# A change to a kernel

A Trainium2 kernel in raw Bass. Each change is traced through the code before it is run; then its result is given, and at the end why.

## The inputs

From the reference program:

~~~python
kernel_name = 'mk_gnn_ffn_d1_gnn_r8_2a9615'
~~~

The reference program's inputs, by name, type and shape:

~~~text
x: float32 [1250, 1024]
src: int32 [20000]
dst: int32 [20000]
edge_type_8: int32 [20000]
L0_gnn_weight: float32 [8, 1024, 1024]
L0_gnn_root: float32 [1024, 1024]
L0_gnn_bias: float32 [1024]
L0_gnn_w_gate: float32 [2048, 1024]
L0_gnn_b_gate: float32 [1024]
L0_ffn_weight: float32 [1024, 1024]
L0_ffn_gamma: float32 [1024]
L0_ffn_beta: float32 [1024]
~~~

## The kernel

This version passes the check below. Parts that the changes do not touch are left out, as marked.

~~~python
import contextlib
from contextlib import ExitStack
import concourse.bass as bass
from concourse import mybir
F32, F32R = mybir.dt.float32, mybir.dt.float32r
F16, BF16, I32 = mybir.dt.float16, mybir.dt.bfloat16, mybir.dt.int32
ALU = mybir.AluOpType
ACT = mybir.ActivationFunctionType
AX = mybir.AxisListType
P = 128
N, D, R, E = 1250, 1024, 8, 20000
TP = 125
NT = N // TP
KT = D // P
H = 512
NH = D // H
EC = E // TP
PAIRS = (E + NT * (2 * P - 1)) // (2 * P)
CH = 2 * PAIRS
AHEAD = 4
GS = 2 * AHEAD
CHX = CH + GS
STG = 4
NB = 5
LN_EPS = 1e-5
MAGIC = 1.5 * 2.0 ** 23
assert PAIRS % AHEAD == 0 and EC % NB == 0
def build(nc, x, src, dst, etype, wall, bias, bgate, wffn, gamma, beta, out):
    ctx = ExitStack()
    with ctx:
        def sb(name, shape, dt):
            return ctx.enter_context(nc.sbuf_tensor(name, shape, dt))
        def sem(name):
            return ctx.enter_context(nc.semaphore(name))
        y_dram = [nc.dram_tensor(f"y_dram{j}", [R * N, H], F32, kind="Internal").ap() for j in range(NH)]
        rz_dram = nc.dram_tensor("rz_dram", [2 * NH * N, H], F32, kind="Internal").ap()
        agg_dram = nc.dram_tensor("agg_dram", [N, H], F32, kind="Internal").ap()
        inv_dram = nc.dram_tensor("inv_dram", [P * NT * R, 1], F32, kind="Internal").ap()
        tern_dram = nc.dram_tensor("tern_dram", [KT * P, D], BF16, kind="Internal").ap()
        y2_dram = nc.dram_tensor("y2_dram", [N, D], F32, kind="Internal").ap()
        xn_dram = nc.dram_tensor("xn_dram", [N, D], F32, kind="Internal").ap()
        xt_hi = sb("xt_hi", [P, KT, N], F32R)
        xt_lo = sb("xt_lo", [P, KT, N], F32R)
        w_hi = sb("w_hi", [P, 2, KT, H], F32R)
        w_lo = sb("w_lo", [P, 2, KT, H], F32R)
        w_stage = sb("w_stage", [P, STG, H], F32)
# ... lines 47 to 51 left out
        evict = sb("evict", [P, 2, H], F32)
        extra = sb("extra", [P, 2 * D], F32)
# ... lines 54 to 61 left out
        mv = sb("mv", [P, NT, 2], F32)
# ... lines 63 to 65 left out
        def bank(name):
            return ctx.enter_context(nc.psum_tensor(name, [P, H], F32))
# ... lines 68 to 74 left out
        MB = len(mb)
        big = agg[:, :, :].rearrange("p t c -> p (t c)")
        gbig = gath[:, :, :].rearrange("p s c -> p (s c)")
        T = [big[:, i * D:(i + 1) * D] for i in range(5)]
        G = [gbig[:, i * D:(i + 1) * D] for i in range(3)]
        EV = evict[:, :, :].rearrange("p s c -> p (s c)")
        X0, X1 = extra[:, 0:D], extra[:, D:2 * D]
        gslot = [gath[:, i, :] for i in range(6)] + [extra[:, i * H:(i + 1) * H] for i in range(2)]
        U_left = [extra[:, D + i * H:D + (i + 1) * H] for i in range(2)]
        s_const = sem("s_const")
        s_x = [sem(f"s_x{t}") for t in range(NT)]
        s_dve = sem("s_dve")
        xl_ready = sem("xl_ready")
        tr_ready = sem("tr_ready")
        tr_hi = sem("tr_hi")
        tr_lo = sem("tr_lo")
        sd_ready = sem("sd_ready")
        sd_done = sem("sd_done")
# ... lines 93 to 102 left out
        part_in = sem("part_in")
        part_out = sem("part_out")
        w_landed = [sem(f"w_landed{i}") for i in range(STG)]
        w_hi_done = sem("w_hi_done")
        w_lo_done = sem("w_lo_done")
        y_ready = sem("y_ready")
        y_free = sem("y_free")
        y_stored = [sem("y_stored0"), sem("y_stored1")]
        oh_ready = sem("oh_ready")
# ... lines 112 to 125 left out
        agg_added = sem("agg_added")
        root_added = sem("root_added")
        ul_in = sem("ul_in")
        s_bg = sem("s_bg")
        up_in = sem("up_in")
        ur_out = sem("ur_out")
        w_kept = sem("w_kept")
        u_summed = sem("u_summed")
        a_in = [sem("a_in0"), sem("a_in1")]
        x_in = [sem("x_in0"), sem("x_in1")]
        z_in = [sem("z_in0"), sem("z_in1")]
# ... lines 137 to 172 left out
        OHW = NB * (P + 2 * CH + CH + TP + 3 + NT * R)
        def batch_slot(s):
            at, res = s * OHW, []
            for w in (P, 2 * CH, CH, TP + 3, NT * R):
                res.append(big16[:, at:at + NB * w].rearrange("p (c w) -> p c w", c=NB))
                at += NB * w
            return res
# ... lines 180 to 183 left out
        WS = w_stage[:, :, :].rearrange("p s c -> p (s c)")
        A = [G[0], G[1]]
# ... lines 186 to 188 left out
        Xn = [WS[:, 0:D], WS[:, D:2 * D]]
        Xe = [Xn[0], Xn[1], Xx[0]]
        Ze = [Zz[0], Zz[1], Xx[1]]
        E_ORDER = [NT - 2, NT - 1] + list(range(NT - 2))
        exb, evb = extra[:, :].bitcast(BF16), EV.bitcast(BF16)
        Qb = [exb[:, 0:D], exb[:, D:2 * D], exb[:, 2 * D:3 * D]]
        qT = [q[:, 0:KT * TP].rearrange("p (k n) -> p k n", k=KT) for q in (exb[:, 3 * D:4 * D], evb[:, 0:D])]
        XA = T + G + [X0, X1]
        TR_BEFORE = [(0, 1), (2,), (3, 4), (5, 6, 7), (8, 9)] + [()] * 5
        LN_GROUPS = ((0, 3), (3, NT))
        cntt, capt, base, delta_t, cap_i, tmp10 = (sm[:, 10 * i:10 * i + 10] for i in range(6))
        smc = lambda i: sm[:, 60 + i:61 + i]
        nmean = amax
# ... lines 202 to 208 left out
        rows = lambda ap, t: ap[t * TP:(t + 1) * TP, :]
        rz_v = rz_dram.rearrange("(u n) c -> n u c", u=2 * NH)
# ... lines 211 to 215 left out
        LOOPS = (
# ... lines 217 to 221 left out
        ROOT_R = 17
        def stored(u):
            return (u - 1 if isinstance(u, int) and u > ROOT_R else u) * NT
        def loop(eng, iters):
            return eng.Fori(0, iters) if iters > 1 else contextlib.nullcontext(0)
        def sorts(n, s, m):
            return n == 2 and s * NT + m < EC // NB // 2
        block = ctx.enter_context(nc.Block())
        def with_pairs(n, s, m):
            pairs = LOOPS[n][3]
            if pairs is None:
                return []
            at = sum(pairs[:s * NT + m])
            return range(at, at + pairs[s * NT + m])
        def with_chunks(n, s, m):
            pairs = with_pairs(n, s, m)
            if not pairs:
                return []
            first, last = 2 * pairs[0], 2 * (pairs[-1] + 1)
            if LOOPS[n][4] == 1:
                if len(pairs) == 2:
                    first -= 1
                elif last < 2 * sum(LOOPS[n][3]):
                    last -= 1
            return range(first, last)
        def places(count):
            return PLACES.get(count, [KT - 1 - (count - 1 - q) * 6 // count for q in range(count)])
        PLACES = {5: (2, 3, 5, 6, 7)}
        def before(n):
            return sum(lp[1] * sum(lp[3]) for lp in LOOPS[:n] if lp[3] and lp[4] == LOOPS[n][4])
        def lo_half(dve, n0, t):
            for h in range(2):
                dve.wait_ge(tr_hi, n0 + h + 1)
                dst3 = (xt_lo[:, 4 * h:4 * h + 4, t * TP:(t + 1) * TP])
                hi3 = f(xt_hi[:, 4 * h:4 * h + 4, t * TP:(t + 1) * TP])
                dve.tensor_tensor(dst3, tb[h][:, 0:4 * TP].rearrange("p (k n) -> p k n", k=4), hi3,
                                  ALU.subtract).then_inc(tr_lo, 1)
        @block.sync
        def _(sp):
            def load_w(g, k):
                sp.dma_start(w_stage[:, k % STG, :], wall[g * P:(g + 1) * P, :]).then_inc(w_landed[k % STG], 16)
            for t in range(3):
                sp.dma_start(XA[t][0:TP, :], rows(x, t)).then_inc(s_x[t], 16)
                load_w(t, t)
            load_w(3, 3)
            for t in range(3, NT):
                sp.dma_start(XA[t][0:TP, :], rows(x, t)).then_inc(s_x[t], 16)
                if t < 3 + KT - STG:
                    k = t - 3 + STG
                    sp.wait_ge(w_lo_done, k - STG + 1)
                    load_w(k, k)
            for n, (first, iters, units, _, half) in enumerate(LOOPS):
                table, t0 = ((y_dram[0], 0), (y_dram[1], 8), (rz_dram, 16))[0 if first < 8 else 1 if first < 16 else 2]
                with loop(sp, iters) as i:
                    for s in range(units):
                        u = i * units + (first + s)
                        for m in range(NT):
                            if m < KT:
                                sp.wait_ge(w_lo_done, u * KT + (KT + m - STG + 1))
                                sp.dma_start(w_stage[:, m % STG, :], wall[bass.ds(u * (KT * P) + (KT + m) * P, P), :]
                                             ).then_inc(w_landed[m % STG], 16)
                            if n == 0 and s == 0 and m == 5:
                                sp.wait_ge(tr_lo, 2 * NT)
                                for a, t in ((src, ei[0]), (dst, ei[1]), (etype, ex[11].bitcast(I32))):
                                    sp.dma_start(t, a.rearrange("(p c) -> p c", p=TP)).then_inc(s_edges, 16)
                            if (n, s) != (4, 1):
                                sp.wait_ge(y_free, stored(u) + (m + 3))
                                sp.dma_start(table[bass.ds(i * (units * N) + ((first - t0 + s) * N + m * TP), TP), :],
                                             evict[0:TP, m % 2, :]).then_inc(y_stored[m % 2], 16)
                            if (n, s, m) == (5, 0, 4):
                                sp.wait_ge(u_summed, 16)
                                for t in range(2):
                                    sp.dma_start(U_left[t][0:TP, :], rz_dram[t * TP:(t + 1) * TP, :]).then_inc(ul_in, 16)
                            if (n, s, m) == (5, 1, 8):
                                sp.wait_ge(agg_added, 2 * PAIRS + MB)
                                sp.dma_start(rz_dram[N:2 * N, :].rearrange("(t p) c -> p t c", p=TP), agg[0:TP, :, :]
                                             ).then_inc(ur_out, 16)
                            if n == 1 and s == 1 and m < KT:
                                sp.wait_ge(tern_c, m + 1)
                                sp.dma_start(tern_dram[m * P:(m + 1) * P, :], tern_out[m % 2]
                                             ).then_inc(tern_st[m % 2], 16)
            for k in range(KT):
                sp.wait_ge(w_lo_done, 21 * KT + k - STG + 1)
                load_w(21 * KT + k, k)
            def load_u(t):
                sp.dma_start(A[t % 2][0:TP, :].rearrange("p (u c) -> p u c", u=2), rz_v[t * TP:(t + 1) * TP, 0:2, :]
                             ).then_inc(a_in[t % 2], 16)
            sp.wait_ge(ur_out, 16)
            sp.wait_ge(w_lo_done, 22 * KT)
            for t in (2, 3):
                sp.dma_start(Xn[t % 2][0:TP, :].rearrange("p (u c) -> p u c", u=2), rz_v[t * TP:(t + 1) * TP, 0:2, :]
                             ).then_inc(up_in, 16)
            for t in range(NT + 2):
                s = t % 2
                if t < NT:
# ... lines 317 to 320 left out
                    elif t == 1:
                        sp.wait_ge(th_done, 2)
                        sp.wait_ge(tr_ready, 2 * NT + 4)
                    sp.dma_start(Xx[s][0:TP, :], rows(x, t)).then_inc(x_in[s], 16)
                if 2 <= t < NT:
                    sp.wait_ge(y2_ready, 2 * (t - 1))
                    sp.dma_start(rows(y2_dram, t - 2), Zz[s][0:TP, :]).then_inc(y2_out[s], 16)
                    sp.wait_ge(y2_out[s], 16 * (t // 2))
                    sp.wait_ge(n_ready, t - 1)
# ... lines 330 to 332 left out
                if 2 <= t < NT:
                    sp.wait_ge(xn_ready, t - 1)
                    sp.dma_start(rows(xn_dram, t - 2), Xn[s][0:TP, :]).then_inc(xn_out[s], 16)
            def load_y(v):
                if v >= 3:
                    sp.wait_ge(o_out[v % 3], 16 * (v // 3))
                sp.dma_start(Ze[v % 3][0:TP, :], rows(y2_dram, E_ORDER[v])).then_inc(ze_in[v % 3], 16)
            ternary = tern_dram.rearrange("(o p) c -> p o c", p=P)
            sp.wait_ge(base_ready, NT)
# ... lines 342 to 344 left out
            for q in range(2):
                sp.wait_ge(y2_out[q], 16 * (NT // 2 - 1))
                sp.wait_ge(xn_out[q], 16 * (NT // 2 - 1))
            sp.dma_start(Xe[2][0:TP, :], rows(xn_dram, E_ORDER[2])).then_inc(xe_in[2], 16)
            sp.dma_start(tern_w[0].rearrange("p o k c -> p o (k c)"), ternary[:, 0:4, :]).then_inc(s_tern, 16)
            load_y(2)
            for v in range(NT):
                sp.wait_ge(f_done, 2 * (v + 1))
                sp.dma_start(rows(out, E_ORDER[v]), Ze[v % 3][0:TP, :]).then_inc(o_out[v % 3], 16)
                if v + 3 < NT:
                    load_y(v + 3)
# ... lines 356 to 358 left out
        def _(pe):
            def transpose_tile(src_tile, n0):
                for h in range(2):
                    if n0 + h >= 2:
                        pe.wait_ge(tr_lo, n0 + h - 1)
                    for q in range(4):
                        ins = pe.transpose(tb[h][:, q * TP:(q + 1) * TP],
                                           src_tile[0:TP, (4 * h + q) * P:(4 * h + q + 1) * P], ident[0:TP, 0:TP])
                    ins.then_inc(tr_ready, 1)
            def transpose_u(t):
                for h, part in enumerate((U_left[t][0:TP, :], agg[0:TP, t, :])):
                    pe.wait_ge(tr_lo, 2 * NT + 2 * t + h - 1)
                    for q in range(4):
                        ins = pe.transpose(tb[h][:, q * TP:(q + 1) * TP], part[:, q * P:(q + 1) * P], ident[0:TP, 0:TP])
                    ins.then_inc(tr_ready, 1)
            def ranks():
                w2 = 2 * EC
                pe.wait_ge(s_const, 7)
                pe.wait_ge(oh_tile, 1)
                for q in range(NT // 2):
                    for n, tri, m in ((2 * q, ones_b, P), (2 * q + 1, low_tri, TP)):
                        if n >= 2:
                            pe.wait_ge(rank_used, n - 1)
                        pe.matmul(ab[n % 2][0:m, 0:w2], tri[:, 0:m], oh_t[:, q * w2:(q + 1) * w2], start=True, stop=True
                                  ).then_inc(rank_ready, 1)
            def chunk(c, e, pair, b):
                pe.wait_ge(msg_lo_done, c + 1)
                if e == 0:
                    pe.wait_ge(agg_added, pair + 1)
                pe.matmul(mb[b][0:TP, :], onehot[:, e, 0:TP], msg_hi[:, e, :], start=e == 0, stop=False)
                pe.matmul(mb[b][0:TP, :], onehot[:, e, 0:TP], msg_lo[:, e, :], start=False, stop=e == 1
                          ).then_inc(agg_mm, 1)
            def sort_batch(b, s):
                ohl, rhs, _, ohlow, oh80 = batches[s]
                pe.wait_ge(oh_ready, b + 1)
                for c in range(NB):
                    end = c == NB - 1
                    pe.matmul(perm_b[:, 0:2 * CH], ohl[:, c, :], rhs[:, c, :], start=False, stop=end, skip_group_check=True)
                    ins = pe.matmul(cnt_b[0:TP, 0:NT * R], ohlow[:, c, 0:TP], oh80[:, c, :], start=False, stop=end,
                                    skip_group_check=True)
                ins.then_inc(oh_used, 1)
            def products(bank_j, s, k, m):
                xh, xl = xt_hi[:, k, m * TP:(m + 1) * TP], xt_lo[:, k, m * TP:(m + 1) * TP]
                o = bank_j[0:TP, :]
                pe.matmul(o, xh, w_hi[:, s, k, :], start=k == 0, stop=False)
                pe.matmul(o, xh, w_lo[:, s, k, :], start=False, stop=False)
                return pe.matmul(o, xl, w_hi[:, s, k, :], start=False, stop=k == KT - 1)
            pe.wait_ge(s_const, 5)
            for n, (first, iters, units, pairs, half) in enumerate(LOOPS):
                with loop(pe, iters) as i:
                    for s in range(units):
                        for m in range(NT):
                            u = i * units + (first + s)
                            if n == 0 and s == 0:
                                for t in TR_BEFORE[m]:
                                    pe.wait_ge(xl_ready, t + 1)
                                    transpose_tile(XA[t], 2 * t)
                                pe.wait_ge(tr_lo, 2 * (m + 1))
                            todo = [(i * (2 * sum(pairs)) + (2 * before(n) + c + half * CH), c % 2,
                                     i * sum(pairs) + (before(n) + c // 2 + half * PAIRS), (before(n) + c // 2) % MB)
                                    for c in with_chunks(n, s, m)]
                            if (n, s) == (4, 1) and m >= 2:
                                pe.wait_ge(root_added, m - 1)
                            elif (n, s) == (5, 0) and m < 2:
                                pe.wait_ge(root_added, NT - 1 + m)
                            else:
                                pe.wait_ge(y_free, stored(u) + (m + 1))
                            gaps = {}
                            for q in range(len(todo)):
                                gaps.setdefault(places(len(todo))[q], []).append(todo[q])
                            for k in range(KT):
                                if m == 0:
                                    pe.wait_ge(w_lo_done, u * KT + (k + 1))
                                ins = products(yb[m % 2], s % 2, k, m)
                                if k == KT - 1:
                                    ins.then_inc(y_ready, 1)
                                for c in gaps.get(k, []):
                                    chunk(*c)
                            if n == 0 and (s, m) == (0, NT - 1):
                                ranks()
                            if n == 1 and s == 1 and m < KT:
                                pe.wait_ge(tern_ready, m + 1)
                                if m >= 2:
# ... lines 442 to 450 left out
                            if sorts(n, s, m):
                                sort_batch(i * (EC // NB // 2) + (s * NT + m), m % 2)
                            if (n, s) == (5, 1) and m in (7, 8):
                                pe.wait_ge(ul_in, 32)
                                pe.wait_ge(agg_added, 2 * PAIRS + MB)
                                transpose_u(m - 7)
            def gate(t, j):
                pe.wait_ge(tr_lo, 2 * NT + 2 * (t + 1))
                if t >= 2:
                    pe.wait_ge(gate_taken, 2 * (t - 2) + j + 1)
                for k in range(KT):
                    if t == 0:
                        pe.wait_ge(w_lo_done, (20 + j) * KT + k + 1)
                    ins = products(gb[t % 2][j], j, k, t)
                ins.then_inc(gate_ready[j], 1)
            def transpose_a(t):
                if t < 4:
                    pe.wait_ge(up_in, 32)
                else:
                    pe.wait_ge(a_in[t % 2], 16 * (t // 2))
                transpose_tile((Xn if t < 4 else A)[t % 2], 2 * NT + 2 * t)
            pe.wait_ge(y_free, stored(20) + 2)
            for t, j in ((0, 0), (1, 0), (0, 1), (1, 1)):
                gate(t, j)
            transpose_a(2)
            transpose_a(3)
            for t in range(2, NT):
                gate(t, 0)
                if 2 < t < NT - 1:
                    transpose_a(t + 1)
                gate(t, 1)
            def transpose_q(t):
                pe.wait_ge(q_ready, t + 1)
                if t >= 2:
                    pe.wait_ge(qt_done, t - 1)
                else:
                    pe.wait_ge(tr_lo, 4 * NT)
                tbb = tb[t % 2][:, :].bitcast(BF16)
                for k in range(KT):
                    ins = pe.transpose(tbb[:, k * P:k * P + TP], Qb[t % 3][0:TP, k * P:(k + 1) * P], ident_b[0:TP, 0:TP])
                ins.then_inc(qt_ready, 1)
# ... lines 492 to 507 left out
        def _(act):
            def tr_half(n, t, h):
                act.wait_ge(tr_ready, n + 1)
                act.activation(xt_hi[:, 4 * h:4 * h + 4, t * TP:(t + 1) * TP],
                               tb[h][:, 0:4 * TP].rearrange("p (k n) -> p k n", k=4), ACT.Copy).then_inc(tr_hi, 1)
            def w_split_hi(landed, s, k):
                act.wait_ge(w_landed[k % STG], landed)
                act.activation(w_hi[:, s, k, :], w_stage[:, k % STG, :], ACT.Copy).then_inc(w_hi_done, 1)
            act.sem_inc(y_free, 2)
            for k in range(KT // 2):
                w_split_hi(16, 0, k)
            def sqrt_group(g):
                t0, t1 = LN_GROUPS[g]
                act.wait_ge(sd_ready, g + 1)
                act.activation(mv[0:TP, t0:t1, 1], mv[0:TP, t0:t1, 1], ACT.Sqrt).then_inc(sd_done, 1)
            sqrt_group(0)
            for k in range(KT // 2, KT):
                w_split_hi(32, 0, k)
            for n, (first, iters, units, pairs, half) in enumerate(LOOPS):
                with loop(act, iters) as i:
                    for s in range(units):
                        u = i * units + (first + s)
                        for m in range(NT):
                            if n == 0 and s == 0 and m < NT // 2:
                                for t in TR_BEFORE[m]:
                                    for h in range(2):
                                        tr_half(2 * t + h, t, h)
                                if m == 0:
                                    sqrt_group(1)
                            def next_weights():
                                if 1 <= m <= KT:
                                    k = m - 1
                                    if k == 0 and first + s > 0:
                                        act.wait_ge(y_ready, u * NT)
                                    w_split_hi(u * 32 + 16 * (2 + k // STG + 1), (s + 1) % 2, k)
                            if not with_pairs(n, s, m):
                                next_weights()
                            for p in with_pairs(n, s, m):
                                q = before(n) + p
                                for e in range(2):
# ... lines 548 to 555 left out
                                    act.wait_ge(agg_mm, i * (2 * sum(pairs)) + (2 * q + e + half * CH + 1))
                                    act.activation(msg_hi[:, e, :], gslot[s6], ACT.Copy, scale=scale).then_inc(msg_hi_done, 1)
                                if p == with_pairs(n, s, m)[0]:
                                    next_weights()
                            if (n, s) != (4, 1):
                                act.wait_ge(y_ready, u * NT + (m + 1))
                                if n > 0 or s > 0 or m > 1:
                                    act.wait_ge(y_stored[m % 2], stored(u) * 8 + 16 * (m // 2))
                                act.activation(evict[0:TP, m % 2, :], yb[m % 2][0:TP, :], ACT.Copy).then_inc(y_free, 1)
                            if (n, s) == (5, 1) and m in (7, 8):
                                for h in range(2):
                                    tr_half(2 * NT + 2 * (m - 7) + h, m - 7, h)
                            if n == 1 and s == 1 and m < KT:
                                act.wait_ge(tern_t, m + 1)
                                if m >= 2:
                                    act.wait_ge(tern_st[m % 2], 16 * (m // 2))
                                act.activation(tern_out[m % 2], tb[m % 2][:, :].bitcast(BF16), ACT.Copy
                                               ).then_inc(tern_c, 1)
            act.wait_ge(y_ready, 20 * NT)
            for k in range(KT):
                w_split_hi(16 * (21 * 2 + k // STG + 1), 1, k)
            def tanh(t):
                s = t % 2
                if t >= 2:
                    act.wait_ge(y2_ready, 2 * (t - 1))
                    act.wait_ge(a_in[s], 16 * (t // 2))
                    act.activation(Rr[s][0:TP, :], A[s][0:TP, :], ACT.Tanh).then_inc(th_done, 1)
                else:
                    act.wait_ge(ur_out, 16)
                    for h, part in enumerate((U_left[t][0:TP, :], agg[0:TP, t, :])):
                        ins = act.activation(Rr[s][0:TP, h * H:(h + 1) * H], part, ACT.Tanh)
                    ins.then_inc(th_done, 1)
                act.wait_ge(th_done, t + 1)
                act.wait_ge(x_in[s], 16 * (t // 2 + 1))
                act.wait_ge(s_nm, 1)
                act.activation(A[s][0:TP, :], Xx[s][0:TP, :], ACT.Identity, bias=nmean[0:TP, t:t + 1],
                               scale=mv[0:TP, t, 1:2]).then_inc(xl2_ready, 1)
            for t in range(2):
                tanh(t)
            for t in (2, 3):
                for h in range(2):
                    tr_half(2 * NT + 2 * t + h, t, h)
            for t in range(NT):
                act.wait_ge(sd_ready, t + 3)
                act.activation(sm[0:TP, 0:1], sm[0:TP, 0:1], ACT.Sqrt).then_inc(sd_done, 1)
                if t + 2 < NT:
                    if t >= 2:
                        for h in range(2):
                            tr_half(2 * NT + 2 * (t + 2) + h, t + 2, h)
                    tanh(t + 2)
            for t in range(NT):
# ... lines 607 to 609 left out
                act.activation(qT[t % 2], tb[t % 2][:, :].bitcast(BF16).rearrange("p (k n) -> p k n", k=KT)[:, :, 0:TP],
                               ACT.Copy).then_inc(qt_done, 1)
                if t + 3 < NT:
                    act.wait_ge(q_ready, t + 1)
                    act.dma_start(Xe[t % 3][0:TP, :], rows(xn_dram, E_ORDER[t + 3])).then_inc(xe_in[t % 3], 16)
        @block.vector
        def _(dve):
            steps = [0]
            def done(ins):
                steps[0] += 1
                ins.then_inc(s_dve, 1)
                dve.wait_ge(s_dve, steps[0])
            dve.sem_inc(agg_added, MB)
            def row_stats(tile, mean_var, wait=True):
                for h in range(2):
                    done(dve.bn_stats(stats[0:TP, h, :], tile[:, h * H:(h + 1) * H]))
                done(dve.bn_aggr(mean_var, stats[0:TP, 0:2, :].rearrange("p a b -> p (a b)")))
            def normalise(t):
                dve.tensor_scalar(XA[t][0:TP, :], XA[t][0:TP, :], mv[0:TP, t, 0:1], mv[0:TP, t, 1:2], ALU.subtract, ALU.mult
                                  ).then_inc(xl_ready, 1)
            for g, (t0, t1) in enumerate(LN_GROUPS):
                for t in range(t0, t1):
                    dve.wait_ge(s_x[t], 16)
                    row_stats(XA[t][0:TP, :], mv[0:TP, t, :])
                dve.tensor_scalar(mv[0:TP, t0:t1, 1], mv[0:TP, t0:t1, 1], LN_EPS, None, ALU.add).then_inc(sd_ready, 1)
                dve.wait_ge(sd_done, g + 1)
                done(dve.reciprocal(mv[0:TP, t0:t1, 1], mv[0:TP, t0:t1, 1]))
                for t in range(t0, t1):
                    normalise(t)
                if g == 0:
                    for t in range(2):
                        lo_half(dve, 2 * t, t)
            for t in range(2, NT):
                lo_half(dve, 2 * t, t)
            dve.wait_ge(s_edges, 48)
            done(dve.tensor_copy(srcf, ei[0]))
            done(dve.tensor_copy(dstf, ei[1]))
            done(dve.tensor_scalar(tile_a, dstf, float(TP), None, ALU.is_ge))
# ... lines 648 to 714 left out
            for o in range(KT):
                dve.wait_ge(s_wf[o % 2], 16 * (KT // 2 + o // 2 + 1))
                w = T[o % 2]
                done(dve.tensor_scalar(G2b, w, nthr, None, ALU.is_lt))
                dve.scalar_tensor_tensor(tern_v[o], w, thr, G2b, ALU.is_gt, ALU.subtract).then_inc(tern_ready, 1)
                dve.wait_ge(tern_ready, o + 1)
                done(dve.scalar_tensor_tensor(G2b, w, 1.0, tern_v[o], ALU.mult, ALU.mult, accum_out=asum[:, o:o + 1]))
# ... lines 722 to 729 left out
            def bc(ap, w):
                return ap.unsqueeze(2).to_broadcast([TP, NB, w])
            def io(w):
                return iota[0:TP, 0:w].unsqueeze(1).to_broadcast([TP, NB, w])
# ... lines 734 to 766 left out
            def split(c, at, half):
                e, s6, n = at % 2, at % GS, c + half * CH
                factor = w_slot[:, s6, :] if half == 0 else w_all[:, bass.ds(c, 1)]
                dve.wait_ge(agg_mm, n + 1)
                dve.tensor_scalar(onehot[:, e, 0:TP], iota[:, 0:TP], low_s[:, bass.ds(c, 1)], None, ALU.is_equal)
                dve.wait_ge(msg_hi_done, n + 1)
                dve.scalar_tensor_tensor(msg_lo[:, e, :], gslot[s6], factor, f(msg_hi[:, e, :]),
                                         ALU.mult, ALU.subtract).then_inc(msg_lo_done, 1)
                if half == 0:
                    dve.tensor_copy(w_all[:, bass.ds(c, 1)], w_slot[:, s6, :]).then_inc(w_kept, 1)
            def add(p, at, half):
                v = dve.value_load(tile_i[0:1, bass.ds(p, 1)], min_val=0, max_val=NT - 1)
                dve.wait_ge(agg_mm, 2 * p + (2 * half * PAIRS + 4))
                dve.wait_ge(agg_added, p + (half * PAIRS + MB))
                acc = agg[0:TP, bass.ds(v, 1), :]
                dve.tensor_tensor(acc, acc, mb[at % MB][0:TP, :].unsqueeze(1), ALU.add).then_inc(agg_added, 1)
            def edges(first, last, half):
                def step(p, at):
                    for e in range(2):
                        split(2 * p + (2 + e), 2 * at + 2 + e, half)
                    add(p, at, half)
# ... lines 788 to 821 left out
            for t in range(NT):
# ... lines 823 to 835 left out
                done(dve.tensor_scalar(sm[0:TP, 1:2], mvt[:, 1:2], LN_EPS, LN_EPS, ALU.add, ALU.mult))
                dve.tensor_tensor(sm[0:TP, 0:1], sm[0:TP, 1:2], mvt[:, 1:2], ALU.add).then_inc(sd_ready, 1)
                if t >= 2:
                    dve.wait_ge(xn_out[s], 16 * (t // 2))
                else:
                    dve.wait_ge(s_bc, 32)
                    dve.wait_ge(tr_ready, 2 * NT + 8)
                dve.scalar_tensor_tensor(xn, z, mvt[:, 0:1], X0[0:TP, :], ALU.subtract, ALU.mult).then_inc(n_ready, 1)
                dve.wait_ge(sd_done, t + 3)
                done(dve.reciprocal(sm[0:TP, 0:1], sm[0:TP, 0:1]))
                dve.wait_ge(n_ready, t + 1)
                dve.scalar_tensor_tensor(xn, xn, sm[0:TP, 0:1], X1[0:TP, :], ALU.mult, ALU.add).then_inc(xn_ready, 1)
# ... lines 848 to 882 left out
        def _(pool):
# ... lines 884 to 893 left out
            pool.sem_inc(agg_mm, 2)
            def w_split_lo(done_hi, s, k):
                pool.wait_ge(w_hi_done, done_hi)
                pool.tensor_tensor(w_lo[:, s, k, :], w_stage[:, k % STG, :], f(w_hi[:, s, k, :]), ALU.subtract
                                   ).then_inc(w_lo_done, 1)
            for k in range(KT):
                w_split_lo(k + 1, 0, k)
            def triangles():
                pool.wait_ge(tr_lo, 2 * NT)
                pool.memset(ones_b, 1.0)
                pool.memset(low_tri, 1.0).then_inc(s_const, 1)
                pool.wait_ge(s_const, 6)
                pool.affine_select(out=low_tri, in_=low_tri, compare_op=ALU.is_gt, fill=0.0, base=0,
                                   pattern=[[1, 128]], channel_multiplier=-1).then_inc(s_const, 1)
            def load_ffn(o):
                if o >= 2:
                    pool.wait_ge(wf_used, o - 1)
                if o >= KT:
                    pool.wait_ge(scratch_free, 1)
                pool.dma_start(T[o % 2], wffn[(o % KT) * P:(o % KT + 1) * P, :]).then_inc(s_wf[o % 2], 16)
            def part_sum(n):
                pool.wait_ge(part_in, n + 1)
                pool.partition_all_reduce(psums[:, 0:2], both, P, bass.bass_isa.ReduceOp.add).then_inc(part_out, 1)
# ... lines 917 to 929 left out
            def set_agg(half):
                pool.dma_start(agg[0:TP, :, :], bias[half * H:(half + 1) * H].unsqueeze(0).unsqueeze(0).to_broadcast([TP, NT, H])
                               ).then_inc(agg_set, 16)
            for n, (first, iters, units, pairs, half) in enumerate(LOOPS):
# ... lines 934 to 953 left out
                with loop(pool, iters) as i:
                    for s in range(units):
                        u = i * units + (first + s)
                        for m in range(NT):
# ... lines 958 to 967 left out
                            if (n, s, m) == (4, 1, 2):
                                for q in range(2):
                                    pool.wait_ge(y_stored[q], 16 * ROOT_R * NT // 2)
                                pool.dma_start(rz_dram[0:N, :], agg_dram, accum_op=ALU.add, max_dma_last_dim=4 * H
                                               ).then_inc(u_summed, 16)
                            if n == 0 and s == 0 and m == 5:
                                triangles()
                            if n == 0 and s == 0 and 6 <= m:
                                load_ffn(2 * m - 12)
                                load_ffn(2 * m - 11)
# ... lines 978 to 985 left out
            for q in range(2):
                pool.wait_ge(y_stored[q], 8 * stored(20))
            pool.dma_start(EV[0:TP, :], bgate.unsqueeze(0).to_broadcast([TP, D])).then_inc(s_bg, 16)
            pool.wait_ge(agg_added, 2 * PAIRS + MB)
            pool.wait_ge(th_done, 2)
            pool.wait_ge(tr_ready, 2 * NT + 4)
            for ap, dest in ((gamma, X0), (beta, X1)):
                pool.dma_start(dest[0:TP, :], ap.unsqueeze(0).to_broadcast([TP, D])).then_inc(s_bc, 16)
            pool.wait_ge(s_bg, 16)
            for t in range(NT):
                s = t % 2
                a, xx, r, z = (b[s][0:TP, :] for b in (A, Xx, Rr, Zz))
                pool.wait_ge(xl2_ready, t + 1)
                pool.tensor_tensor(r, r, a, ALU.subtract)
                pool.tensor_tensor(xx, xx, a, ALU.add)
                pool.wait_ge(z_in[s], 16 * (t // 2 + 1))
                pool.tensor_tensor(z, z, EV[0:TP, :], ALU.add).then_inc(base_ready, 1)
            pool.wait_ge(gm_in, 1)
            pool.partition_all_reduce(gms[0:TP, :], gmx[0:TP, :], TP, bass.bass_isa.ReduceOp.max).then_inc(gm_out, 1)
def kernel(**inputs):
# ... lines 1006 to 1012 left out
    wall = np.concatenate([m[:, j * H:(j + 1) * H] for m, j in mats], axis=0)
# ... lines 1014 to 1020 left out
    args = [nc.dram_tensor(f"in_{k}", v.shape, mybir.dt.from_np(v.dtype), kind="ExternalInput").ap()
            for k, v in arrays.items()]
    args.append(nc.dram_tensor("out_y", (N, D), F32, kind="ExternalOutput").ap())
# ... lines 1024 to 1027 left out
~~~

## The check

Each version is built for the chip and then run in the instruction-level simulator with its race detector on. The run must end, and the outputs must be finite and agree with the reference within bounds. A version can fail by a data race, a semaphore race, a deadlock, NaN or inf, wrong values, a read of memory that it has not written, or a refusal by the build. The simulator fills memory that was never written with NaN and refuses most reads of bytes that still belong to an earlier tile.

## Change 1, to the kernel above

~~~diff
--- before.py
+++ after.py
@@ -80,7 +80,7 @@
         EV = evict[:, :, :].rearrange("p s c -> p (s c)")
         X0, X1 = extra[:, 0:D], extra[:, D:2 * D]
         gslot = [gath[:, i, :] for i in range(6)] + [extra[:, i * H:(i + 1) * H] for i in range(2)]
-        U_left = [extra[:, D + i * H:D + (i + 1) * H] for i in range(2)]
+        U_left = [extra[:, i * H:(i + 1) * H] for i in (2, 3, 0, 1)]
         s_const = sem("s_const")
         s_x = [sem(f"s_x{t}") for t in range(NT)]
         s_dve = sem("s_dve")
@@ -103,6 +103,7 @@
         part_in = sem("part_in")
         part_out = sem("part_out")
         w_landed = [sem(f"w_landed{i}") for i in range(STG)]
+        w_first = [sem(f"w_first{k}") for k in range(KT)]
         w_hi_done = sem("w_hi_done")
         w_lo_done = sem("w_lo_done")
         y_ready = sem("y_ready")
@@ -127,7 +128,6 @@
         root_added = sem("root_added")
         ul_in = sem("ul_in")
         s_bg = sem("s_bg")
-        up_in = sem("up_in")
         ur_out = sem("ur_out")
         w_kept = sem("w_kept")
         u_summed = sem("u_summed")
@@ -194,8 +194,9 @@
         Qb = [exb[:, 0:D], exb[:, D:2 * D], exb[:, 2 * D:3 * D]]
         qT = [q[:, 0:KT * TP].rearrange("p (k n) -> p k n", k=KT) for q in (exb[:, 3 * D:4 * D], evb[:, 0:D])]
         XA = T + G + [X0, X1]
-        TR_BEFORE = [(0, 1), (2,), (3, 4), (5, 6, 7), (8, 9)] + [()] * 5
-        LN_GROUPS = ((0, 3), (3, NT))
+        TRANSPOSE_AT = {(0, 1): 1, (1, 5): 2, (2, 3): 3, (3, 3): 4, (4, 5): 5, (5, 1): 6, (5, 5): 7, (6, 1): 8, (6, 5): 9}
+        LN_GROUPS = ((0, 2), (2, 5), (5, NT))
+        first_stage = [w_stage[:, 2, :], w_stage[:, 3, :], evict[:, 0, :], evict[:, 1, :]] + [w_stage[:, k, :] for k in range(STG)]
         cntt, capt, base, delta_t, cap_i, tmp10 = (sm[:, 10 * i:10 * i + 10] for i in range(6))
         smc = lambda i: sm[:, 60 + i:61 + i]
         nmean = amax
@@ -260,16 +261,23 @@
         def _(sp):
             def load_w(g, k):
                 sp.dma_start(w_stage[:, k % STG, :], wall[g * P:(g + 1) * P, :]).then_inc(w_landed[k % STG], 16)
-            for t in range(3):
+            def load_x(t):
                 sp.dma_start(XA[t][0:TP, :], rows(x, t)).then_inc(s_x[t], 16)
-                load_w(t, t)
-            load_w(3, 3)
-            for t in range(3, NT):
-                sp.dma_start(XA[t][0:TP, :], rows(x, t)).then_inc(s_x[t], 16)
-                if t < 3 + KT - STG:
-                    k = t - 3 + STG
-                    sp.wait_ge(w_lo_done, k - STG + 1)
-                    load_w(k, k)
+            def load_first(k):
+                if k >= 6:
+                    sp.wait_ge(w_lo_done, k - 5)
+                sp.dma_start(first_stage[k], wall[k * P:(k + 1) * P, :]).then_inc(w_first[k], 16)
+            for t in range(2):
+                load_x(t)
+                load_first(t)
+            for k in range(2, 6):
+                load_first(k)
+            load_x(2)
+            load_first(6)
+            load_x(3)
+            load_first(7)
+            for t in range(4, NT):
+                load_x(t)
             for n, (first, iters, units, _, half) in enumerate(LOOPS):
                 table, t0 = ((y_dram[0], 0), (y_dram[1], 8), (rz_dram, 16))[0 if first < 8 else 1 if first < 16 else 2]
                 with loop(sp, iters) as i:
@@ -280,7 +288,7 @@
                                 sp.wait_ge(w_lo_done, u * KT + (KT + m - STG + 1))
                                 sp.dma_start(w_stage[:, m % STG, :], wall[bass.ds(u * (KT * P) + (KT + m) * P, P), :]
                                              ).then_inc(w_landed[m % STG], 16)
-                            if n == 0 and s == 0 and m == 5:
+                            if n == 0 and s == 0 and m == 7:
                                 sp.wait_ge(tr_lo, 2 * NT)
                                 for a, t in ((src, ei[0]), (dst, ei[1]), (etype, ex[11].bitcast(I32))):
                                     sp.dma_start(t, a.rearrange("(p c) -> p c", p=TP)).then_inc(s_edges, 16)
@@ -294,6 +302,8 @@
                                     sp.dma_start(U_left[t][0:TP, :], rz_dram[t * TP:(t + 1) * TP, :]).then_inc(ul_in, 16)
                             if (n, s, m) == (5, 1, 8):
                                 sp.wait_ge(agg_added, 2 * PAIRS + MB)
+                                for t in (2, 3):
+                                    sp.dma_start(U_left[t][0:TP, :], rz_dram[t * TP:(t + 1) * TP, :]).then_inc(ul_in, 16)
                                 sp.dma_start(rz_dram[N:2 * N, :].rearrange("(t p) c -> p t c", p=TP), agg[0:TP, :, :]
                                              ).then_inc(ur_out, 16)
                             if n == 1 and s == 1 and m < KT:
@@ -307,10 +317,6 @@
                 sp.dma_start(A[t % 2][0:TP, :].rearrange("p (u c) -> p u c", u=2), rz_v[t * TP:(t + 1) * TP, 0:2, :]
                              ).then_inc(a_in[t % 2], 16)
             sp.wait_ge(ur_out, 16)
-            sp.wait_ge(w_lo_done, 22 * KT)
-            for t in (2, 3):
-                sp.dma_start(Xn[t % 2][0:TP, :].rearrange("p (u c) -> p u c", u=2), rz_v[t * TP:(t + 1) * TP, 0:2, :]
-                             ).then_inc(up_in, 16)
             for t in range(NT + 2):
                 s = t % 2
                 if t < NT:
@@ -410,9 +416,9 @@
                         for m in range(NT):
                             u = i * units + (first + s)
                             if n == 0 and s == 0:
-                                for t in TR_BEFORE[m]:
-                                    pe.wait_ge(xl_ready, t + 1)
-                                    transpose_tile(XA[t], 2 * t)
+                                if m == 0:
+                                    pe.wait_ge(xl_ready, 1)
+                                    transpose_tile(XA[0], 0)
                                 pe.wait_ge(tr_lo, 2 * (m + 1))
                             todo = [(i * (2 * sum(pairs)) + (2 * before(n) + c + half * CH), c % 2,
                                      i * sum(pairs) + (before(n) + c // 2 + half * PAIRS), (before(n) + c // 2) % MB)
@@ -434,7 +440,11 @@
                                     ins.then_inc(y_ready, 1)
                                 for c in gaps.get(k, []):
                                     chunk(*c)
-                            if n == 0 and (s, m) == (0, NT - 1):
+                                if n == 0 and s == 0 and (m, k) in TRANSPOSE_AT:
+                                    t = TRANSPOSE_AT[m, k]
+                                    pe.wait_ge(xl_ready, t + 1)
+                                    transpose_tile(XA[t], 2 * t)
+                            if n == 0 and (s, m) == (1, 1):
                                 ranks()
                             if n == 1 and s == 1 and m < KT:
                                 pe.wait_ge(tern_ready, m + 1)
@@ -451,7 +461,7 @@
                             if sorts(n, s, m):
                                 sort_batch(i * (EC // NB // 2) + (s * NT + m), m % 2)
                             if (n, s) == (5, 1) and m in (7, 8):
-                                pe.wait_ge(ul_in, 32)
+                                pe.wait_ge(ul_in, 64)
                                 pe.wait_ge(agg_added, 2 * PAIRS + MB)
                                 transpose_u(m - 7)
             def gate(t, j):
@@ -464,16 +474,14 @@
                     ins = products(gb[t % 2][j], j, k, t)
                 ins.then_inc(gate_ready[j], 1)
             def transpose_a(t):
-                if t < 4:
-                    pe.wait_ge(up_in, 32)
-                else:
-                    pe.wait_ge(a_in[t % 2], 16 * (t // 2))
-                transpose_tile((Xn if t < 4 else A)[t % 2], 2 * NT + 2 * t)
+                pe.wait_ge(a_in[t % 2], 16 * (t // 2))
+                transpose_tile(A[t % 2], 2 * NT + 2 * t)
             pe.wait_ge(y_free, stored(20) + 2)
+            pe.wait_ge(ul_in, 64)
+            for t in (2, 3):
+                transpose_u(t)
             for t, j in ((0, 0), (1, 0), (0, 1), (1, 1)):
                 gate(t, j)
-            transpose_a(2)
-            transpose_a(3)
             for t in range(2, NT):
                 gate(t, 0)
                 if 2 < t < NT - 1:
@@ -513,33 +521,42 @@
             def w_split_hi(landed, s, k):
                 act.wait_ge(w_landed[k % STG], landed)
                 act.activation(w_hi[:, s, k, :], w_stage[:, k % STG, :], ACT.Copy).then_inc(w_hi_done, 1)
-            act.sem_inc(y_free, 2)
-            for k in range(KT // 2):
-                w_split_hi(16, 0, k)
+            def first_hi(k):
+                act.wait_ge(w_first[k], 16)
+                act.activation(w_hi[:, 0, k, :], first_stage[k], ACT.Copy).then_inc(w_hi_done, 1)
             def sqrt_group(g):
                 t0, t1 = LN_GROUPS[g]
                 act.wait_ge(sd_ready, g + 1)
                 act.activation(mv[0:TP, t0:t1, 1], mv[0:TP, t0:t1, 1], ACT.Sqrt).then_inc(sd_done, 1)
+            act.sem_inc(y_free, 2)
+            for k in range(3):
+                first_hi(k)
             sqrt_group(0)
-            for k in range(KT // 2, KT):
-                w_split_hi(32, 0, k)
+            for k in range(3, 6):
+                first_hi(k)
+            for h in range(2):
+                tr_half(h, 0, h)
+            for k in range(6, KT):
+                first_hi(k)
             for n, (first, iters, units, pairs, half) in enumerate(LOOPS):
                 with loop(act, iters) as i:
                     for s in range(units):
                         u = i * units + (first + s)
                         for m in range(NT):
-                            if n == 0 and s == 0 and m < NT // 2:
-                                for t in TR_BEFORE[m]:
-                                    for h in range(2):
-                                        tr_half(2 * t + h, t, h)
-                                if m == 0:
-                                    sqrt_group(1)
+                            if n == 0 and s == 0:
+                                for k in range(KT):
+                                    if (m, k) in TRANSPOSE_AT:
+                                        t = TRANSPOSE_AT[m, k]
+                                        for h in range(2):
+                                            tr_half(2 * t + h, t, h)
+                                if m in (0, 3):
+                                    sqrt_group(1 if m == 0 else 2)
                             def next_weights():
                                 if 1 <= m <= KT:
                                     k = m - 1
                                     if k == 0 and first + s > 0:
                                         act.wait_ge(y_ready, u * NT)
-                                    w_split_hi(u * 32 + 16 * (2 + k // STG + 1), (s + 1) % 2, k)
+                                    w_split_hi(u * 32 + 16 * (k // STG + 1), (s + 1) % 2, k)
                             if not with_pairs(n, s, m):
                                 next_weights()
                             for p in with_pairs(n, s, m):
@@ -559,6 +576,8 @@
                                     next_weights()
                             if (n, s) != (4, 1):
                                 act.wait_ge(y_ready, u * NT + (m + 1))
+                                if n == 0 and s == 0 and m == 0:
+                                    act.wait_ge(w_lo_done, 4)
                                 if n > 0 or s > 0 or m > 1:
                                     act.wait_ge(y_stored[m % 2], stored(u) * 8 + 16 * (m // 2))
                                 act.activation(evict[0:TP, m % 2, :], yb[m % 2][0:TP, :], ACT.Copy).then_inc(y_free, 1)
@@ -573,7 +592,7 @@
                                                ).then_inc(tern_c, 1)
             act.wait_ge(y_ready, 20 * NT)
             for k in range(KT):
-                w_split_hi(16 * (21 * 2 + k // STG + 1), 1, k)
+                w_split_hi(16 * (20 * 2 + k // STG + 1), 1, k)
             def tanh(t):
                 s = t % 2
                 if t >= 2:
@@ -582,6 +601,7 @@
                     act.activation(Rr[s][0:TP, :], A[s][0:TP, :], ACT.Tanh).then_inc(th_done, 1)
                 else:
                     act.wait_ge(ur_out, 16)
+                    act.wait_ge(tr_ready, 2 * NT + 8)
                     for h, part in enumerate((U_left[t][0:TP, :], agg[0:TP, t, :])):
                         ins = act.activation(Rr[s][0:TP, h * H:(h + 1) * H], part, ACT.Tanh)
                     ins.then_inc(th_done, 1)
@@ -590,13 +610,13 @@
                 act.wait_ge(s_nm, 1)
                 act.activation(A[s][0:TP, :], Xx[s][0:TP, :], ACT.Identity, bias=nmean[0:TP, t:t + 1],
                                scale=mv[0:TP, t, 1:2]).then_inc(xl2_ready, 1)
-            for t in range(2):
-                tanh(t)
             for t in (2, 3):
                 for h in range(2):
                     tr_half(2 * NT + 2 * t + h, t, h)
+            for t in range(2):
+                tanh(t)
             for t in range(NT):
-                act.wait_ge(sd_ready, t + 3)
+                act.wait_ge(sd_ready, len(LN_GROUPS) + t + 1)
                 act.activation(sm[0:TP, 0:1], sm[0:TP, 0:1], ACT.Sqrt).then_inc(sd_done, 1)
                 if t + 2 < NT:
                     if t >= 2:
@@ -627,20 +647,26 @@
             def normalise(t):
                 dve.tensor_scalar(XA[t][0:TP, :], XA[t][0:TP, :], mv[0:TP, t, 0:1], mv[0:TP, t, 1:2], ALU.subtract, ALU.mult
                                   ).then_inc(xl_ready, 1)
-            for g, (t0, t1) in enumerate(LN_GROUPS):
-                for t in range(t0, t1):
-                    dve.wait_ge(s_x[t], 16)
-                    row_stats(XA[t][0:TP, :], mv[0:TP, t, :])
+            def statistics(t):
+                dve.wait_ge(s_x[t], 16)
+                row_stats(XA[t][0:TP, :], mv[0:TP, t, :])
+            def roots(g):
+                t0, t1 = LN_GROUPS[g]
                 dve.tensor_scalar(mv[0:TP, t0:t1, 1], mv[0:TP, t0:t1, 1], LN_EPS, None, ALU.add).then_inc(sd_ready, 1)
                 dve.wait_ge(sd_done, g + 1)
                 done(dve.reciprocal(mv[0:TP, t0:t1, 1], mv[0:TP, t0:t1, 1]))
                 for t in range(t0, t1):
                     normalise(t)
-                if g == 0:
-                    for t in range(2):
-                        lo_half(dve, 2 * t, t)
-            for t in range(2, NT):
+            def split_x(t):
                 lo_half(dve, 2 * t, t)
+            for t in range(2):
+                statistics(t)
+            roots(0)
+            for step, ts in ((split_x, (0, 1)), (statistics, (2, 3, 4)), (roots, (1,)), (split_x, (2,)), (statistics, (5, 6)),
+                             (split_x, (3,)), (statistics, (7, 8)), (split_x, (4,)), (statistics, (9,)), (roots, (2,)),
+                             (split_x, range(5, NT))):
+                for t in ts:
+                    step(t)
             dve.wait_ge(s_edges, 48)
             done(dve.tensor_copy(srcf, ei[0]))
             done(dve.tensor_copy(dstf, ei[1]))
@@ -839,9 +865,8 @@
                     dve.wait_ge(xn_out[s], 16 * (t // 2))
                 else:
                     dve.wait_ge(s_bc, 32)
-                    dve.wait_ge(tr_ready, 2 * NT + 8)
                 dve.scalar_tensor_tensor(xn, z, mvt[:, 0:1], X0[0:TP, :], ALU.subtract, ALU.mult).then_inc(n_ready, 1)
-                dve.wait_ge(sd_done, t + 3)
+                dve.wait_ge(sd_done, len(LN_GROUPS) + t + 1)
                 done(dve.reciprocal(sm[0:TP, 0:1], sm[0:TP, 0:1]))
                 dve.wait_ge(n_ready, t + 1)
                 dve.scalar_tensor_tensor(xn, xn, sm[0:TP, 0:1], X1[0:TP, :], ALU.mult, ALU.add).then_inc(xn_ready, 1)
@@ -897,7 +922,8 @@
                 pool.tensor_tensor(w_lo[:, s, k, :], w_stage[:, k % STG, :], f(w_hi[:, s, k, :]), ALU.subtract
                                    ).then_inc(w_lo_done, 1)
             for k in range(KT):
-                w_split_lo(k + 1, 0, k)
+                pool.wait_ge(w_hi_done, k + 1)
+                pool.tensor_tensor(w_lo[:, 0, k, :], first_stage[k], f(w_hi[:, 0, k, :]), ALU.subtract).then_inc(w_lo_done, 1)
             def triangles():
                 pool.wait_ge(tr_lo, 2 * NT)
                 pool.memset(ones_b, 1.0)
@@ -970,7 +996,7 @@
                                     pool.wait_ge(y_stored[q], 16 * ROOT_R * NT // 2)
                                 pool.dma_start(rz_dram[0:N, :], agg_dram, accum_op=ALU.add, max_dma_last_dim=4 * H
                                                ).then_inc(u_summed, 16)
-                            if n == 0 and s == 0 and m == 5:
+                            if n == 0 and s == 0 and m == 7:
                                 triangles()
                             if n == 0 and s == 0 and 6 <= m:
                                 load_ffn(2 * m - 12)
@@ -988,16 +1014,17 @@
             pool.dma_start(EV[0:TP, :], bgate.unsqueeze(0).to_broadcast([TP, D])).then_inc(s_bg, 16)
             pool.wait_ge(agg_added, 2 * PAIRS + MB)
             pool.wait_ge(th_done, 2)
-            pool.wait_ge(tr_ready, 2 * NT + 4)
+            pool.wait_ge(tr_ready, 2 * NT + 8)
             for ap, dest in ((gamma, X0), (beta, X1)):
                 pool.dma_start(dest[0:TP, :], ap.unsqueeze(0).to_broadcast([TP, D])).then_inc(s_bc, 16)
-            pool.wait_ge(s_bg, 16)
             for t in range(NT):
                 s = t % 2
                 a, xx, r, z = (b[s][0:TP, :] for b in (A, Xx, Rr, Zz))
                 pool.wait_ge(xl2_ready, t + 1)
                 pool.tensor_tensor(r, r, a, ALU.subtract)
                 pool.tensor_tensor(xx, xx, a, ALU.add)
+                if t == 0:
+                    pool.wait_ge(s_bg, 16)
                 pool.wait_ge(z_in[s], 16 * (t // 2 + 1))
                 pool.tensor_tensor(z, z, EV[0:TP, :], ALU.add).then_inc(base_ready, 1)
             pool.wait_ge(gm_in, 1)
~~~

### Trace

**1. The diff, hunk by hunk.**
- `U_left` becomes four H-wide slices of `extra`, in the order 2, 3, 0, 1.
- `w_first` adds eight semaphores, and `up_in` is removed.
- `TRANSPOSE_AT`, three `LN_GROUPS` and `first_stage` replace the old tables.
- sync: the prologue is rewritten around `load_x`/`load_first`. The edge load moves from m=5 to m=7. Loads of `U_left[2]` and `U_left[3]` are added at (5,1,8), and the `up_in` loads with their `w_lo_done` wait go.
- tensor: transposes of x move inside the k loop. `ranks()` moves to (1,1). The `ul_in` threshold goes from 32 to 64. `transpose_u(2)` and `transpose_u(3)` precede the gates.
- scalar: `first_hi`, a new placement of `tr_half`/`sqrt_group`, landed counts lower by 2 per stage, a `w_lo_done` 4 wait, and tanh after the t=2,3 halves.
- vector: steps are reordered, and the `sd_done` offset becomes `len(LN_GROUPS)`.
- gpsimd: the first w_lo reads `first_stage`. `triangles()` moves to m=7, the `tr_ready` threshold becomes 28, and the `s_bg` wait moves.

**2. First weights.** `first_stage` is ws2, ws3, ev0, ev1, ws0, ws1, ws2, ws3. k=6 reuses ws2 (k=0) after `w_lo_done` 1, and k=7 reuses ws3 (k=1) after 2. `w_lo` is the later reader of each stage, since it waits for `w_hi_done`, so both reuses are ordered. `evict` slots 0 and 1 hold k=2 and k=3. ACT waits `w_lo_done, 4` before the first eviction, which covers both slots because m=1 follows on the same queue behind that wait. The loop load at u=0, m=0 writes ws0 after `w_lo_done` 5, meaning k=4 is finished. All of these writes are guarded.

**3. Landed counts.** `w_landed[0]` now starts with the loop loads. For u=0, k=0, ACT waits 16 and k=4 waits 32. For u=1, k=0 it waits 48, and two loads per stage have gone before. The tail loads for unit 21 follow 20 units × 2 = 40 loads per stage, and ACT waits 16·(40+1). The constants agree.

**4. Start of the x pipeline: can it deadlock?** PE transposes tile 0 and ACT runs `tr_half` 0 after k=5. DVE `split_x(0)` then brings `tr_lo` to 2, and products of m=0 begin. After k=1, tile 1 is transposed (`xl_ready` 2, from group 0). ACT at m=0 does tile 1's halves, then `sqrt_group(1)`. DVE reaches `roots(1)` after split 0, 1 and statistics 2 to 4, which need only loads and those halves. Tile 2 at (1,5) needs `xl_ready` 3, from `roots(1)`. Tile 4 at (3,3) needs 5, the last of group 1. ACT at m=3 does tile 4's halves before `sqrt_group(2)`, and DVE's split of 4 precedes `roots(2)`. Tile 5 at (4,5) needs `xl_ready` 6, and PE at m=5 needs `tr_lo` 12. The last tile, 9, goes at (6,5), before m=9 needs `tr_lo` 20. This part advances.

**5. `load_ffn` against `triangles`.** Formerly `triangles()` at m=5 waited for `tr_lo` 20 before `load_ffn(0)` at m=6. Now `load_ffn(0)` and `load_ffn(1)` at m=6 write T[0] and T[1], which are XA[0] and XA[1], ahead of that wait. Are those tiles still being read? ACT's `w_hi` for unit 1 comes after tile 1's `tr_half` on ACT's queue, and that needed `tr_ready` 4. So any Pool wait for `w_hi` of unit 1 before m=6 would order the overwrite. Pool's in-loop w_lo lines are partly left out, so this is not settled. At m=7, `triangles()` precedes `load_ffn(2)`, so that load and `load_ffn(3)` are covered.

**6. `ranks()` at (1,1).** It waits for `s_const` 7 from triangles and for `oh_tile`. The number of units in loop 0 is left out, so whether s=1 exists there is not printed.

**7. `U_left[2]` and `U_left[3]`.** They take `extra` slots 0 and 1, which are `gslot[6]` and `gslot[7]`. The loads wait `agg_added, 2 * PAIRS + MB`, so every message has been consumed. The bytes are free. Does anyone wait for these loads before they can be issued?

**8. The `ul_in` wait.** Producers printed: at (5,0,4) two loads give 32, and at (5,1,8) two more give 64. Consumer: PE, in unit (5,1) with m=7, runs
`pe.wait_ge(ul_in, 64)` and then `transpose_u(0)`, after the products of m=7 and before those of m=8.
The sync queue at (5,1,8) meets, in program order, the store wait `sp.wait_ge(y_free, stored(u) + (m + 3))` first, and only then the `if (n, s, m) == (5, 1, 8)` block.

Numbers: `ROOT_R` is 17 and corresponds to (4,1), so (5,1) is u=19 and `stored(19)` = 180. SP waits for `y_free` 191. Increments are 2 at the start, plus 10 for each of the 18 evicted units before u=19, that is 182. Then 191 needs nine evictions of unit 19, the ninth being m=8.

ACT's eviction of m=8 waits `y_ready, u * NT + 9`. That is the increment on PE's last product of m=8. PE cannot issue it while it stands at m=7 on `ul_in` 64, with `ul_in` at 32.

**9. Can anything break the cycle?** ACT is held as well: after evicting m=7 it enters `tr_half(2 * NT, 0, 0)`, which waits for `tr_ready` 21 from the very `transpose_u(0)` that PE has not reached. Could `y_free` come from elsewhere? Its printed increments are ACT's alone, and `stored` drops exactly the one unit, 17, that ACT does not evict, so the total has no spare. The store at m=7 waits for 190, which is met, so SP advances to m=8 and stops there. With the old threshold of 32, PE passed m=7 on the loads of (5,0,4). The cycle PE → SP → ACT → PE is closed on every schedule.

**10. After the cycle.** `transpose_u(2)` and `transpose_u(3)` wait `ul_in` 64 and use the ring at n0 = 24 to 27. ACT handles those halves before `tanh`, which matches PE's order. `tanh(0)` and `tanh(1)` add `tr_ready` 28, so whatever they write comes after all four tiles have been transposed. gamma and beta overwrite `extra` after `th_done` 2 and `tr_ready` 28, which replaces DVE's removed wait, since `s_bc` follows. The moved `s_bg` wait still precedes the first read of `EV`. The `sd_ready` and `sd_done` offsets become 3+t+1, matching three groups. No second fault is found here.

**11. Weighing.** The possible overwrite in step 5 depends on unseen lines and is probably ordered by the weight chain. The wait in step 8 is certain: PE needs 64 from loads that sit behind a store which needs PE's next tile. The forecast is a hang late in unit (5,1), with PE on `ul_in`, SP on `y_free` and ACT on `tr_ready`.

Verdict before the run: it deadlocks (chance of passing: 4 in 100).

### Result

The version deadlocked.

~~~text
DeadlockException: Deadlock detected!
simulate(): machine quiescent with 25 timeline(s) still parked — deadlock:
  core 0 I-10156: parked on SemWait { wait: SyncWait { sync_type: semaphore, id: 113, ant_name: Some("tr_ready"), wait_mode: sem_ge_imm, wait_value: Some(21), wait_reg: None }, receive_overhead_ns: 8 }
  core 0 I-13187: parked on SemWait { wait: SyncWait { sync_type: semaphore, id: 114, ant_name: Some("tr_hi"), wait_mode: sem_ge_imm, wait_value: Some(21), wait_reg: None }, receive_overhead_ns: 7 }
[cut]
~~~

## Trying a fix

Step 8 found this cycle. In the cut message, `tr_ready` 21 is ACT's first `tr_half` and `tr_hi` 21 is DVE's `lo_half`; both need `transpose_u(0)`, held at `ul_in` 64. It reads only `U_left[0]`, so the in-loop threshold must be 32.

~~~diff
--- before.py
+++ after.py
@@ -462,5 +462,5 @@
                                 sort_batch(i * (EC // NB // 2) + (s * NT + m), m % 2)
                             if (n, s) == (5, 1) and m in (7, 8):
-                                pe.wait_ge(ul_in, 64)
+                                pe.wait_ge(ul_in, 32)
                                 pe.wait_ge(agg_added, 2 * PAIRS + MB)
                                 transpose_u(m - 7)
~~~

PE passes m=7 on the first two loads, so m=8 reaches `y_free` 191 and releases the others. Those later increments are ordered after the counted 32 through PE's m=7 wait, `y_ready` and `y_free`, so the m=8 wait should not race. The wait for 64 before `transpose_u(2)` stays. The risk is DVE's left-out order of halves against the gates, and left-out writers over `agg` tiles 2 and 3. Chance of passing: 82 in 100.

The patched version passed the check.

The pass confirms that a threshold of 32 at m = 7 and 8 frees the queue and that sharing `ul_in` raises no semaphore race in the check; the version was not run on a chip. The patch cures the fault and gives up nothing: the late loads and the wait for 64 stay. The cause's "reads only `U_left[0]`" is false: `transpose_u(0)` also reads `agg[0:TP, t, :]`, guarded by `agg_added`. The forecast's risks about left-out lines were guesses, and none stopped the run.

## Why change 1 failed

The rule, from the code: a wait must not need an increment whose issue itself waits, directly or through other queues, for work that stands after that wait. Before the change, the threshold of 32 counted only the loads at (5, 0, 4), issued a unit earlier, and that protected these lines. The Trainium skill's page on debugging hangs names unsatisfiable semaphore waits as a cause, so a chip would hang too (not run).

The trace in hindsight. The forecast was right. Steps 8 and 9 decided it, and they hold.

Step 8 takes loop 5 to start at u = 18. `LOOPS` is left out, but `ROOT_R = 17` with the (4, 1) exemption fits.

Steps 5 and 6 rested on left-out lines. The patched version keeps both the earlier `load_ffn(0)` and `ranks()` at (1, 1). Its pass shows that `ranks()` does not stall the run, and that the checker found no race in the T[0] and T[1] overwrite. That settles nothing about the chip.

To carry over. When new loads are added to a semaphore that an existing wait uses and its threshold is raised, find where the loads stand on the issuing queue, and check that no wait ahead of them there needs work that the raised wait holds back.
